# Two-layer transformer decoder with distance attention, experts and quantized feed-forward

A Trainium2 kernel in Tile, and a series of changes to it. Each change is traced through the code, then its result is given.

The kernel keeps the four batch items in the SBUF tiles `x0` to `x3` and runs six phases over them, each phase opening its own tile pools. In `l0_attn`, `distances` builds squared query-key distances for a pair of heads with TensorE matmuls into PSUM and VectorE writes into `wg`, `weights` turns them into inverse-square weights on ScalarE, and `mix` applies them to the values in `vt`, whose columns of ones also yield the row sums. `distances` runs two steps ahead of `mix`, so the pools bound how many `wg` and `gate` tiles can be live. `l1_attn` is a windowed attention in which each 128-token block after the first also reads the last 32 keys of the block in front, their values held in `vlow` and their weights in `pL`. Tile derives semaphore waits from the tile accesses, and a pool slot passes to its next tile once all accessors of the earlier tile are done.

## The inputs

The reference program's inputs, by name, type and shape:

~~~text
x: float32 [4, 512, 128]
ctx_1024: float32 [4, 32, 128]
mask_1xSxS2_ff0: float32 [1, 512, 32]
mask_BxS2_bf0: bool [4, 32]
L0_attn_W_in: float32 [128, 4096]
L0_attn_b_in: float32 [4096]
L0_attn_W_out: float32 [1024, 128]
L0_attn_b_out: float32 [128]
L0_xattn_kernel_q: float32 [1, 1, 128, 128]
L0_xattn_kernel_k: float32 [1, 1, 128, 128]
L0_xattn_kernel_v: float32 [1, 1, 128, 128]
L0_xattn_bias_q: float32 [128]
L0_xattn_bias_k: float32 [128]
L0_xattn_bias_v: float32 [128]
L0_ffn_q_w: float32 [128, 128]
L0_ffn_q_b: float32 [128]
L0_ffn_k_w: float32 [128, 64]
L0_ffn_k_b: float32 [64]
L0_ffn_v_w: float32 [128, 64]
L0_ffn_v_b: float32 [64]
L0_ffn_o_w: float32 [128, 128]
L0_ffn_o_b: float32 [128]
L0_ffn_router_w: float32 [128, 8]
L0_ffn_router_b: float32 [8]
L0_ffn_w1: float32 [8, 128, 256]
L0_ffn_b1: float32 [8, 256]
L0_ffn_w2: float32 [8, 256, 128]
L0_ffn_b2: float32 [8, 128]
L1_attn_wq: float32 [128, 1024]
L1_attn_wk: float32 [128, 1024]
L1_attn_wv: float32 [128, 1024]
L1_attn_wo: float32 [1024, 128]
L1_attn_q_norm_w: float32 [1024]
L1_attn_k_norm_w: float32 [1024]
L1_xattn_Wq: float32 [128, 128]
L1_xattn_bq: float32 [128]
L1_xattn_Wkv: float32 [128, 256]
L1_xattn_bkv: float32 [256]
L1_xattn_Wout: float32 [128, 128]
L1_xattn_bout: float32 [128]
L1_ffn_w_gate: float32 [352, 128]
L1_ffn_w_up: float32 [352, 128]
L1_ffn_w_down: float32 [128, 352]
~~~

## The kernel

This version passes the check below. Parts that the changes do not touch are left out, as marked.

~~~python
from contextlib import ExitStack
import concourse.bass as bass
import concourse.tile as tile
from concourse import mybir
from concourse.masks import make_identity
from concourse._compat import with_exitstack
FP = mybir.dt.float32
U8 = mybir.dt.uint8
I32 = mybir.dt.int32
AF = mybir.ActivationFunctionType
ALU = mybir.AluOpType
AX = mybir.AxisListType
PSUM = bass.MemoryType.PSUM
B, S, D = 4, 512, 128
NT = S // 128
SC = 32
H = 16
class Decoder:
    def __init__(self, ctx, tc, a, out):
        self.tc, self.nc, self.a, self.out = tc, tc.nc, a, out
        self.const = ctx.enter_context(tc.tile_pool(name="const", bufs=1))
        self.ln = ctx.enter_context(tc.tile_pool(name="ln", bufs=2))
        self.constants()
    def column(self, pool, src, n, name):
        t = pool.tile([n, 1], FP, name=name)
        self.nc.sync.dma_start(out=t, in_=src.rearrange("(p o) -> p o", o=1))
        return t
    def row(self, pool, src, n, name, parts=128):
        t = pool.tile([parts, n], FP, name=name)
        self.nc.scalar.dma_start(out=t, in_=src.partition_broadcast(parts))
        return t
    def matrix(self, pool, src, name):
        t = pool.tile(list(src.shape), FP, name=name)
        self.nc.sync.dma_start(out=t, in_=src)
        return t
    def constants(self):
        nc, c, a = self.nc, self.const, self.a
        self.x = []
        for b in range(B):
            t = c.tile([128, NT, D], FP, name=f"x{b}")
            nc.sync.dma_start(out=t, in_=a["x"][b].rearrange("(i p) d -> p i d", p=128))
            self.x.append(t)
        self.ident = c.tile([128, 128], FP, name="ident")
        make_identity(nc, self.ident)
        self.ones = c.tile([128, 128], FP, name="ones")
        nc.vector.memset(self.ones, 1.0)
        self.eps5 = c.tile([128, 1], FP, name="eps5")
        nc.vector.memset(self.eps5, 1e-5)
        self.eps4 = c.tile([128, 1], FP, name="eps4")
        nc.vector.memset(self.eps4, 1e-4)
        self.eps6 = c.tile([128, 1], FP, name="eps6")
        nc.vector.memset(self.eps6, 1e-6)
        ctx = c.tile([128, D], FP, name="ctx")
        nc.sync.dma_start(out=ctx, in_=a["ctx_1024"].rearrange("b s d -> (b s) d"))
        self.ctxT = c.tile([128, B * SC], FP, name="ctxT")
        with self.tc.tile_pool(name="ps_setup", bufs=1, space=PSUM) as ps:
            t = ps.tile([128, 128], FP, name="ctx_ps")
            nc.tensor.transpose(t, ctx, self.ident)
            nc.vector.tensor_copy(self.ctxT, t)
    def norm(self, b, xn):
        nc = self.nc
        st = self.ln.tile([128, NT, 6], FP, name="ln_st")
        mv = self.ln.tile([128, NT, 2], FP, name="ln_mv")
        rs = self.ln.tile([128, NT], FP, name="ln_rs")
# ... lines 65 to 69 left out
        for i in range(NT):
            nc.vector.tensor_scalar(
                xn[:, i, :], self.x[b][:, i, :], mv[:, i, 0:1], rs[:, i : i + 1], ALU.subtract, ALU.mult
            )
    def turn(self, psum_tile, xn, xnT):
        nc = self.nc
        for i in range(NT):
            nc.tensor.transpose(psum_tile[:, i * 128 : (i + 1) * 128], xn[:, i, :], self.ident)
        nc.vector.tensor_copy(xnT, psum_tile)
    def normed(self, b, pool, psum_pool):
        xn = pool.tile([128, NT, D], FP, name="xn")
        self.norm(b, xn)
        xnT = pool.tile([128, S], FP, name="xnT")
        t = psum_pool.tile([128, S], FP, name="pm")
        self.turn(t, xn, xnT)
        return xn, xnT
    def l0_attn(self):
        nc, tc, a = self.nc, self.tc, self.a
        with ExitStack() as ctx:
            pool = lambda name, bufs, **k: ctx.enter_context(tc.tile_pool(name=name, bufs=bufs, **k))
            wp = pool("a0w", 1)
            p1, p2, p3 = pool("a0p1", 1), pool("a0p2", 2), pool("a0p3", 3)
            pg = pool("a0g", 4)
            ps_s = pool("a0ps", 2, space=PSUM)
            ps_a = pool("a0pa", 2, space=PSUM)
            ps_m = pool("a0pm", 2, space=PSUM)
            wqk = wp.tile([128, H, 128], FP, name="wqk")
            wv = wp.tile([128, H * 64], FP, name="wv")
            wgate = wp.tile([128, H * 64], FP, name="wgate")
            src = a["L0_attn_W_in"].rearrange("d (h t) -> d h t", h=H)
            for q in range(4):
                nc.sync.dma_start(out=wqk[:, 4 * q : 4 * q + 4], in_=src[:, 4 * q : 4 * q + 4, 0:128])
            nc.sync.dma_start(out=wgate.rearrange("d (h e) -> d h e", h=H), in_=src[:, :, 192:256])
            nc.sync.dma_start(out=wv.rearrange("d (h e) -> d h e", h=H), in_=src[:, :, 128:192])
            w_out = wp.tile([128, 8, D], FP, name="w_out")
            nc.scalar.dma_start(out=w_out, in_=a["L0_attn_W_out"].rearrange("(r p) d -> p r d", p=128))
            b_in = a["L0_attn_b_in"]
            bqk = wp.tile([128, H], FP, name="bqk")
            nc.sync.dma_start(out=bqk, in_=b_in.rearrange("(h p) -> p h", p=256)[0:128, :])
            bg = wp.tile([128, 8], FP, name="bg")
            bgs = b_in.rearrange("(r u t e) -> u t e r", u=2, t=4, e=64)
            for u in range(2):
                nc.sync.dma_start(out=bg[64 * u : 64 * u + 64, :], in_=bgs[u, 3])
            vb = wp.tile([128, H, 64], FP, name="vb")
            nc.scalar.dma_start(
# ... lines 115 to 117 left out
            quarter = wp.tile([128, 1], FP, name="quarter")
            nc.vector.memset(quarter, 0.25)
            kxs = [wp.tile([128, S], FP, name=f"kx{n}") for n in range(3)]
            for t in kxs:
                nc.vector.memset(t[0:64, :], 1.0)
            vt = wp.tile([128, NT, 8, 192], FP, name="vt")
            for i in range(NT):
                nc.gpsimd.memset(vt[:, i, :, 64:128], 1.0)
            count = [0]
            xnTs = {}
            def distances(b, pr):
                if pr == 0:
                    _, xnTs[b] = self.normed(b, p2, ps_m)
                xnT = xnTs[b]
                wg = pg.tile([128, 2, NT, S], FP, name="wg")
                for u in range(2):
                    h = 2 * pr + u
                    ps = ps_m.tile([128, S], FP, name="pm")
                    nc.tensor.matmul(ps, lhsT=wqk[:, h, :], rhs=xnT, start=True, stop=True)
                    qq = p3.tile([128, S], FP, name="qq")
                    nc.scalar.activation(qq[0:64, :], ps[0:64, :], AF.Square, bias=bqk[0:64, h : h + 1])
                    nc.vector.tensor_scalar(qq[64:128, :], ps[0:64, :], bqk[0:64, h : h + 1], None, ALU.add)
                    kx = kxs[count[0] % 3]
                    count[0] += 1
                    nc.vector.tensor_scalar(
                        kx[64:128, :], ps[64:128, :], bqk[64:128, h : h + 1], -2.0, ALU.add, ALU.mult
                    )
                    ksq = p2.tile([128, S], FP, name="ksq")
                    nc.gpsimd.tensor_tensor(ksq[64:128, :], kx[64:128, :], kx[64:128, :], ALU.mult)
                    k2p = ps_m.tile([128, NT], FP, name="pm")
                    for k in range(NT):
                        nc.tensor.matmul(
                            k2p[:, k : k + 1],
                            lhsT=ksq[64:128, k * 128 : (k + 1) * 128],
                            rhs=quarter[64:128, :],
                            start=True,
                            stop=True,
                        )
                    k2 = p2.tile([128, NT], FP, name="k2")
                    nc.vector.tensor_copy(k2, k2p)
                    for kp in range(2):
                        sp = ps_s.tile([128, 2, S], FP, name="sp")
                        for e in range(2):
                            k = 2 * kp + e
                            nc.tensor.matmul(
                                sp[:, e, :], lhsT=kx[:, k * 128 : (k + 1) * 128], rhs=qq, start=True, stop=True
                            )
                        for e in range(2):
                            k = 2 * kp + e
                            nc.vector.tensor_scalar(
                                wg[:, u, k, :], sp[:, e, :], k2[:, k : k + 1], 0.0, ALU.add, ALU.max
                            )
                gp = ps_m.tile([128, S], FP, name="pm")
                nc.tensor.matmul(gp, lhsT=wgate[:, pr * 128 : (pr + 1) * 128], rhs=xnT, start=True, stop=True)
                gate = pg.tile([128, S], FP, name="gate")
                nc.scalar.activation(gate, gp, AF.Identity, bias=bg[:, pr : pr + 1])
                return wg, gate
            def weights(wg):
                nc.scalar.activation(wg, wg, AF.Sqrt)
                nc.scalar.activation(wg, wg, AF.Ln, bias=self.eps4)
                nc.scalar.activation(wg, wg, AF.Exp, scale=-2.0)
            def values(b):
                xnT = xnTs[b]
                for i in range(NT):
                    for f in range(2):
                        ps = ps_m.tile([128, 8, 64], FP, name="pm")
                        nc.tensor.matmul(
                            ps,
                            lhsT=xnT[:, i * 128 : (i + 1) * 128],
                            rhs=wv[:, f * 512 : (f + 1) * 512],
                            start=True,
                            stop=True,
                        )
                        for u in range(2):
                            nc.vector.tensor_tensor(
                                vt[:, i, 4 * f : 4 * f + 4, 128 * u : 128 * u + 64],
                                ps.rearrange("p (r u) e -> p r u e", u=2)[:, :, u, :],
                                vb[:, 8 * f : 8 * f + 8, :].rearrange("p (r u) e -> p r u e", u=2)[:, :, u, :],
                                ALU.add,
                            )
            def mix(pr, wg, gate, ht):
                rt = p2.tile([128, S], FP, name="rt")
                for u in range(2):
                    av = ps_a.tile([128, S], FP, name="av")
                    for k in range(NT):
                        nc.tensor.matmul(
                            av,
                            lhsT=vt[:, k, pr, 64 * u : 64 * u + 128],
                            rhs=wg[:, u, k, :],
                            start=(k == 0),
                            stop=(k == NT - 1),
                        )
                    o, s = 64 * u, 64 - 64 * u
                    nc.vector.tensor_scalar(rt[o : o + 64, :], av[s : s + 64, :], 1e-4, None, ALU.add)
                    nc.vector.tensor_tensor(ht[o : o + 64, pr, :], av[o : o + 64, :], gate[o : o + 64, :], ALU.mult)
                nc.vector.reciprocal(rt, rt)
                nc.gpsimd.tensor_tensor(ht[:, pr, :], ht[:, pr, :], rt, ALU.mult)
            def project(b, ht):
                x = self.x[b]
                nc.gpsimd.tensor_tensor(x, x, b_out.unsqueeze(1).to_broadcast([128, NT, D]), ALU.add)
                for i in range(NT):
                    ps = ps_m.tile([128, D], FP, name="pm")
                    for r in range(8):
                        nc.tensor.matmul(
                            ps,
                            lhsT=ht[:, r, i * 128 : (i + 1) * 128],
                            rhs=w_out[:, r, :],
                            start=(r == 0),
                            stop=(r == 7),
                        )
                    nc.vector.tensor_tensor(x[:, i, :], ps, x[:, i, :], ALU.add)
            steps = [(b, pr) for b in range(B) for pr in range(H // 2)]
            ready = [distances(*step) for step in steps[:2]]
            for n, (b, pr) in enumerate(steps):
                wg, gate = ready.pop(0)
                weights(wg)
                if pr == 0:
                    values(b)
                    ht = p1.tile([128, 8, S], FP, name="ht")
                if n + 2 < len(steps):
                    ready.append(distances(*steps[n + 2]))
                mix(pr, wg, gate, ht)
                if pr == H // 2 - 1:
                    project(b, ht)
    def l0_xattn(self):
        nc, tc, a = self.nc, self.tc, self.a
        with ExitStack() as ctx:
            pool = lambda name, bufs, **k: ctx.enter_context(tc.tile_pool(name=name, bufs=bufs, **k))
            wp, p2 = pool("x0w", 1), pool("x0p2", 2)
            ps_m = pool("x0pm", 6, space=PSUM)
            wq = self.matrix(wp, a["L0_xattn_kernel_q"][0, 0], "wq")
            wk = self.matrix(wp, a["L0_xattn_kernel_k"][0, 0], "wk")
            wv = self.matrix(wp, a["L0_xattn_kernel_v"][0, 0], "wv")
            bq = self.column(wp, a["L0_xattn_bias_q"], D, "bq")
            bk = self.column(wp, a["L0_xattn_bias_k"], D, "bk")
            bv = self.row(wp, a["L0_xattn_bias_v"], D, "bv", SC)
            mask = wp.tile([128, NT, SC], FP, name="mask")
            nc.scalar.dma_start(out=mask, in_=a["mask_1xSxS2_ff0"][0].rearrange("(i p) j -> p i j", p=128))
            mT = wp.tile([SC, S], FP, name="mT")
            t = ps_m.tile([SC, S], FP, name="pm")
            for i in range(NT):
                nc.tensor.transpose(t[:, i * 128 : (i + 1) * 128], mask[:, i, :], self.ident)
            nc.vector.tensor_copy(mT, t)
            kT = wp.tile([128, B * SC], FP, name="kT")
            t = ps_m.tile([128, B * SC], FP, name="pm")
            nc.tensor.matmul(t, lhsT=wk, rhs=self.ctxT, start=True, stop=True)
            nc.scalar.activation(kT, t, AF.Relu, bias=bk)
            vp = wp.tile([SC, B, D], FP, name="vp")
            t = ps_m.tile([SC, B, D], FP, name="pm")
            for b in range(B):
                nc.tensor.matmul(
                    t[:, b, :], lhsT=self.ctxT[:, b * SC : (b + 1) * SC], rhs=wv, start=True, stop=True
                )
            nc.vector.tensor_tensor(vp, t, bv.unsqueeze(1).to_broadcast([SC, B, D]), ALU.add)
            nc.vector.tensor_scalar(vp, vp, 0.0, None, ALU.max)
            for b in range(B):
                _, xnT = self.normed(b, p2, ps_m)
                t = ps_m.tile([128, S], FP, name="pm")
                nc.tensor.matmul(t, lhsT=wq, rhs=xnT, start=True, stop=True)
                qT = p2.tile([128, S], FP, name="qT")
                nc.scalar.activation(qT, t, AF.Relu, bias=bq)
                t = ps_m.tile([SC, S], FP, name="pm")
                nc.tensor.matmul(t, lhsT=kT[:, b * SC : (b + 1) * SC], rhs=qT, start=True, stop=True)
                lg = p2.tile([SC, S], FP, name="lg")
                nc.scalar.activation(lg, t, AF.Relu, scale=float(D) ** -0.5)
                nc.gpsimd.tensor_tensor(lg, lg, mT, ALU.add)
                t = ps_m.tile([128, NT, D], FP, name="pm")
                for i in range(NT):
                    nc.tensor.matmul(
                        t[:, i, :], lhsT=lg[:, i * 128 : (i + 1) * 128], rhs=vp[:, b, :], start=True, stop=True
                    )
                x = self.x[b]
                nc.vector.scalar_tensor_tensor(x, t, 0.0, x, ALU.max, ALU.add)
    def l0_ffn(self):
        nc, tc, a = self.nc, self.tc, self.a
        E = 8
        with ExitStack() as ctx:
            pool = lambda name, bufs, **k: ctx.enter_context(tc.tile_pool(name=name, bufs=bufs, **k))
# ... lines 296 to 299 left out
            qw = wp.tile([128, H, 32], FP, name="qw")
            kw = wp.tile([128, H, 32], FP, name="kw")
            vw = wp.tile([128, H, 32], FP, name="vw")
            ow = wp.tile([128, 4, D], FP, name="ow")
            qb = wp.tile([128, 4], FP, name="qb")
            kb = wp.tile([128, 4], FP, name="kb")
            vb = wp.tile([128, H, 32], FP, name="vb")
# ... lines 307 to 309 left out
            one4 = wp.tile([128, 1], FP, name="one4")
# ... lines 311 to 313 left out
            sel = wp.tile([128, 4, 32], FP, name="sel")
# ... lines 315 to 331 left out
            w1 = wp.tile([128, E, 256], FP, name="w1")
            nc.sync.dma_start(out=w1, in_=a["L0_ffn_w1"].rearrange("e d f -> d e f"))
            w2 = wp.tile([128, E, 2, D], FP, name="w2")
            nc.sync.dma_start(out=w2, in_=a["L0_ffn_w2"].rearrange("e (c p) d -> p e c d", p=128))
            b1 = wp.tile([128, E, 2], FP, name="b1")
            nc.scalar.dma_start(out=b1, in_=a["L0_ffn_b1"].rearrange("e (c p) -> p e c", p=128))
            b2 = self.matrix(wp, a["L0_ffn_b2"], "b2")
            order = wp.tile([128, E], FP, name="order")
            for e in range(E):
                nc.vector.memset(order[:, e : e + 1], float(E - e))
            mpads = [wp.tile([128, NT, 4, 32], FP, name=f"mpad{n}") for n in range(2)]
            for t in mpads:
                nc.gpsimd.memset(t, 0.0)
            def attention(b):
                xn, xnT = self.normed(b, p2, ps_m)
                qT = p2.tile([128, 4, S], FP, name="qT")
                kT = p2.tile([128, 4, S], FP, name="kT")
                for g in range(4):
                    for w, bias, dst in ((qw, qb, qT), (kw, kb, kT)):
                        t = ps_m.tile([128, S], FP, name="pm")
# ... lines 352 to 354 left out
                v = p2.tile([128, NT, H, 32], FP, name="v")
                for i in range(NT):
                    t = ps_m.tile([128, H, 32], FP, name="pm")
                    nc.tensor.matmul(t, lhsT=xnT[:, i * 128 : (i + 1) * 128], rhs=vw, start=True, stop=True)
                    nc.vector.tensor_tensor(v[:, i], t, vb, ALU.add)
                ao = p2.tile([128, 4, S], FP, name="ao")
                for g in range(4):
                    mpad = mpads[g % 2]
                    for i in range(NT):
                        for jp in range(2):
                            sp = ps_s.tile([128, 2, S], FP, name="sp")
# ... lines 366 to 377 left out
                    t = ps_m.tile([128, S], FP, name="pm")
# ... lines 379 to 382 left out
                    qa = p2.tile([128, S], FP, name="qa")
                    nc.vector.tensor_tensor(qa, t, qT[:, g, :], ALU.add)
                    o = ps_a.tile([128, S], FP, name="av")
                    for k in range(NT):
                        for jp in range(2):
                            sp = ps_s.tile([128, 2, S], FP, name="sp")
# ... lines 389 to 397 left out
                            pt = p3.tile([128, 2, S], FP, name="pt")
# ... lines 399 to 408 left out
                    osb = p2.tile([128, S], FP, name="osb")
                    nc.scalar.copy(osb, o)
                    t = ps_m.tile([128, S], FP, name="pm")
                    nc.tensor.matmul(t, lhsT=sel.rearrange("p j s -> p (j s)"), rhs=osb, start=True, stop=True)
                    rec = p2.tile([128, S], FP, name="rec")
                    nc.vector.reciprocal(rec, t)
                    nc.gpsimd.tensor_tensor(ao[:, g, :], osb, rec, ALU.mult)
                mT = p2.tile([128, S], FP, name="mT")
                t = ps_m.tile([128, S], FP, name="pm")
# ... lines 418 to 421 left out
            def route(mT):
                small = lambda name: p2.tile([128, NT, E], FP, name=name)
                one = lambda name: p2.tile([128, NT], FP, name=name)
                wide = lambda t: t.unsqueeze(2).to_broadcast([128, NT, E])
                t = ps_m.tile([128, NT, E], FP, name="pm")
# ... lines 427 to 435 left out
                nc.vector.tensor_tensor(p, p, wide(s), ALU.mult)
                def first(n):
                    best, key, o, km = one(f"r_b{n}"), small(f"r_k{n}"), small(f"r_o{n}"), one(f"r_km{n}")
                    nc.vector.tensor_reduce(best, p, AX.X, ALU.max)
                    nc.vector.tensor_tensor(key, p, wide(best), ALU.is_equal)
                    nc.vector.tensor_tensor(key, key, order.unsqueeze(1).to_broadcast([128, NT, E]), ALU.mult)
                    nc.vector.tensor_reduce(km, key, AX.X, ALU.max)
                    nc.vector.tensor_tensor(o, key, wide(km), ALU.is_equal)
                    return best, o
# ... lines 445 to 456 left out
            def experts(b, xn, mT, comb):
                t = ps_m.tile([E, S], FP, name="pm")
                for i in range(NT):
                    nc.tensor.transpose(t[:, i * 128 : (i + 1) * 128], comb[:, i, :], self.ident)
                cT = p2.tile([E, S], FP, name="cT")
                nc.vector.tensor_copy(cT, t)
                t = ps_a.tile([128, NT, D], FP, name="av")
                for i in range(NT):
                    nc.tensor.matmul(t[:, i, :], lhsT=cT[:, i * 128 : (i + 1) * 128], rhs=b2, start=True, stop=True)
                acc = p2.tile([128, NT, D], FP, name="acc")
                nc.vector.tensor_copy(acc, t)
                for e in range(E):
                    hp = ps_s.tile([128, 2, S], FP, name="sp")
                    h1 = p3.tile([128, 2, S], FP, name="pt")
# ... lines 471 to 475 left out
                    t = ps_a.tile([128, NT, D], FP, name="av")
# ... lines 477 to 485 left out
                    part = p2.tile([128, NT, D], FP, name="part")
# ... lines 487 to 495 left out
    def l1_attn(self):
        nc, tc, a = self.nc, self.tc, self.a
        NH, WIN, NEG = 8, 16, -1000000000.0
        KW = 160
        with ExitStack() as ctx:
            pool = lambda name, bufs, **k: ctx.enter_context(tc.tile_pool(name=name, bufs=bufs, **k))
# ... lines 502 to 508 left out
            wo = wp.tile([128, NH, D], FP, name="wo")
            nc.sync.dma_start(out=wo, in_=a["L1_attn_wo"].rearrange("(h p) d -> p h d", p=128))
            qn = wp.tile([128, NH], FP, name="qn")
            nc.scalar.dma_start(out=qn, in_=a["L1_attn_q_norm_w"].rearrange("(h p) -> p h", p=128))
            kn = wp.tile([128, NH], FP, name="kn")
            nc.scalar.dma_start(out=kn, in_=a["L1_attn_k_norm_w"].rearrange("(h p) -> p h", p=128))
            rel_i = wp.tile([128, KW], I32, name="rel_i")
            nc.gpsimd.iota(rel_i, pattern=[[1, KW]], base=-32, channel_multiplier=-1)
            rel = wp.tile([128, KW], FP, name="rel")
            nc.vector.tensor_copy(rel, rel_i)
            bias = wp.tile([128, NH, KW], FP, name="bias")
            for h in range(NH):
                nc.vector.tensor_scalar(bias[:, h, :], rel, 2.0**-h, None, ALU.mult)
            nc.gpsimd.affine_select(
                out=bias, in_=bias, pattern=[[0, NH], [-1, KW]], compare_op=ALU.is_ge, fill=NEG,
                base=32, channel_multiplier=1,
            )
            nc.gpsimd.affine_select(
                out=bias, in_=bias, pattern=[[0, NH], [1, KW]], compare_op=ALU.is_ge, fill=NEG,
                base=WIN - 32, channel_multiplier=-1,
            )
            for b in range(B):
                _, xnT = self.normed(b, p2, ps_m)
                qT = p1.tile([128, NH, S], FP, name="qT")
                kT = p1.tile([128, NH, S], FP, name="kT")
                for w, gain, dst in ((wq, qn, qT), (wk, kn, kT)):
                    ss = ps_q.tile([128, S], FP, name="ss")
                    for h in range(NH):
                        t = ps_m.tile([128, S], FP, name="pm")
                        nc.tensor.matmul(t, lhsT=w[:, h * 128 : (h + 1) * 128], rhs=xnT, start=True, stop=True)
                        sq = p2.tile([128, S], FP, name="sq")
                        nc.scalar.activation(sq, t, AF.Square)
                        nc.vector.tensor_copy(dst[:, h, :], t)
                        nc.tensor.matmul(ss, lhsT=self.ones, rhs=sq, start=(h == 0), stop=(h == NH - 1))
                    r = p2.tile([128, S], FP, name="r")
                    nc.scalar.activation(r, ss, AF.Sqrt, bias=self.eps6, scale=1.0 / (NH * 128))
                    nc.vector.reciprocal(r, r)
                    for h in range(NH):
                        nc.vector.scalar_tensor_tensor(
                            dst[:, h, :], dst[:, h, :], gain[:, h : h + 1], r, ALU.mult, ALU.mult
                        )
                v = p2.tile([128, NT, NH, 128], FP, name="v")
                for i in range(NT):
                    for f in range(2):
                        t = ps_m.tile([128, 4, 128], FP, name="pm")
                        nc.tensor.matmul(
                            t,
                            lhsT=xnT[:, i * 128 : (i + 1) * 128],
                            rhs=wv[:, f * 512 : (f + 1) * 512],
                            start=True,
# ... lines 559 to 561 left out
                vlow = p1.tile([32, NT - 1, NH, 128], FP, name="vlow")
                nc.sync.dma_start(out=vlow, in_=v[96:128, 0 : NT - 1])
                for i in range(NT):
                    c0 = 32 if i == 0 else 0
                    p = p2.tile([128, NH, KW], FP, name="p")
                    for f in range(2):
                        sp = ps_s.tile([128, 4, 256], FP, name="sp")
                        for u in range(4):
                            h = 4 * f + u
                            nc.tensor.matmul(
                                sp[:, u, c0:KW],
                                lhsT=qT[:, h, i * 128 : (i + 1) * 128],
                                rhs=kT[:, h, i * 128 - 32 + c0 : (i + 1) * 128],
# ... lines 575 to 577 left out
                        nc.vector.scalar_tensor_tensor(
                            p[:, 4 * f : 4 * f + 4, c0:KW],
                            sp[:, :, c0:KW],
                            128.0**-0.5,
                            bias[:, 4 * f : 4 * f + 4, c0:KW],
                            ALU.mult,
                            ALU.add,
                        )
                    pw = p[:, :, c0:KW]
                    wide = lambda t: t.unsqueeze(2).to_broadcast([128, NH, KW - c0])
                    m = p2.tile([128, NH], FP, name="m")
                    nc.vector.tensor_reduce(m, pw, AX.X, ALU.max)
                    nc.vector.tensor_tensor(pw, pw, wide(m), ALU.subtract)
                    nc.scalar.activation(pw, pw, AF.Exp)
                    nc.vector.tensor_reduce(m, pw, AX.X, ALU.add)
                    nc.vector.reciprocal(m, m)
                    nc.gpsimd.tensor_tensor(pw, pw, wide(m), ALU.mult)
                    pT = p2.tile([128, NH, 128], FP, name="pT")
                    for f in range(2):
                        t = ps_m.tile([128, 4, 128], FP, name="pm")
                        for u in range(4):
                            nc.tensor.transpose(t[:, u, :], p[:, 4 * f + u, 32:KW], self.ident)
                        nc.vector.tensor_copy(pT[:, 4 * f : 4 * f + 4, :], t)
                    if i:
                        pL = p2.tile([32, NH, 128], FP, name="pL")
                        for f in range(2):
                            t = ps_m.tile([32, 4, 128], FP, name="pm")
                            for u in range(4):
                                nc.tensor.transpose(t[:, u, :], p[:, 4 * f + u, 0:32], self.ident)
                            nc.vector.tensor_copy(pL[:, 4 * f : 4 * f + 4, :], t)
                    yT = p2.tile([128, NH, 128], FP, name="yT")
                    for f in range(2):
                        t = ps_m.tile([128, 4, 128], FP, name="pm")
                        for u in range(4):
                            h = 4 * f + u
                            nc.tensor.matmul(t[:, u, :], lhsT=v[:, i, h, :], rhs=pT[:, h, :], start=True, stop=i == 0)
                            if i:
                                nc.tensor.matmul(
                                    t[:, u, :],
                                    lhsT=vlow[:, i - 1, h, :],
                                    rhs=pL[:, h, :],
# ... lines 619 to 622 left out
                    t = ps_m.tile([128, D], FP, name="pm")
                    for h in range(NH):
                        nc.tensor.matmul(t, lhsT=yT[:, h, :], rhs=wo[:, h, :], start=(h == 0), stop=(h == NH - 1))
                    x = self.x[b]
                    nc.vector.tensor_tensor(x[:, i, :], t, x[:, i, :], ALU.add)
    def l1_xattn(self):
        nc, tc, a = self.nc, self.tc, self.a
        with ExitStack() as ctx:
            pool = lambda name, bufs, **k: ctx.enter_context(tc.tile_pool(name=name, bufs=bufs, **k))
# ... lines 632 to 640 left out
            m8 = wp.tile([128, B * SC], U8, name="m8")
            nc.scalar.dma_start(out=m8, in_=a["mask_BxS2_bf0"].rearrange("b j -> (b j)").partition_broadcast(128))
            mask = wp.tile([128, B, SC], FP, name="mask")
            nc.vector.tensor_copy(mask.rearrange("p b j -> p (b j)"), m8)
            nc.vector.tensor_scalar(mask, mask, -3.0e38, 3.0e38, ALU.mult, ALU.mult)
            hm = wp.tile([128, H], FP, name="hm")
            nc.gpsimd.memset(hm, 1.0)
            nc.gpsimd.affine_select(
                out=hm, in_=hm, pattern=[[-8, H]], compare_op=ALU.is_ge, fill=0.0, base=0, channel_multiplier=1
            )
            nc.gpsimd.affine_select(
                out=hm, in_=hm, pattern=[[8, H]], compare_op=ALU.is_ge, fill=0.0, base=7, channel_multiplier=-1
            )
            vm = wp.tile([128, 4, D], FP, name="vm")
            nc.gpsimd.memset(vm, 1.0)
            for r in range(4):
                q = vm[32 * r : 32 * r + 32]
                nc.gpsimd.affine_select(
                    out=q, in_=q, pattern=[[-32, 4], [1, D]], compare_op=ALU.is_ge, fill=0.0,
                    base=-8 * r, channel_multiplier=0,
                )
                nc.gpsimd.affine_select(
                    out=q, in_=q, pattern=[[32, 4], [-1, D]], compare_op=ALU.is_ge, fill=0.0,
                    base=8 * r + 7, channel_multiplier=0,
                )
            kT = wp.tile([128, B * SC], FP, name="kT")
            t = ps_m.tile([128, B * SC], FP, name="pm")
            nc.tensor.matmul(t, lhsT=wkv[:, 0:D], rhs=self.ctxT, start=True, stop=True)
            nc.scalar.activation(kT, t, AF.Identity, bias=bk)
            for b in range(B):
                kd = p2.tile([128, H, SC], FP, name="kd")
# ... lines 672 to 677 left out
                c4 = p2.tile([128, 4, SC], FP, name="c4")
                nc.vector.tensor_copy(c4, self.ctxT[:, b * SC : (b + 1) * SC].unsqueeze(1).to_broadcast([128, 4, SC]))
                t = ps_m.tile([128, D], FP, name="pm")
# ... lines 681 to 683 left out
                vr = p2.tile([128, D], FP, name="vr")
                nc.vector.tensor_tensor(vr, t, bv, ALU.add)
                vd = p2.tile([128, 4, D], FP, name="vd")
                nc.vector.tensor_tensor(vd, vr.unsqueeze(1).to_broadcast([128, 4, D]), vm, ALU.mult)
                _, xnT = self.normed(b, p2, ps_m)
                t = ps_m.tile([128, S], FP, name="pm")
                nc.tensor.matmul(t, lhsT=wq, rhs=xnT, start=True, stop=True)
                qT = p2.tile([128, S], FP, name="qT")
                nc.scalar.activation(qT, t, AF.Identity, bias=bq)
                pT = p2.tile([128, 4, S], FP, name="pT")
                for i in range(NT):
                    t = ps_m.tile([128, H, SC], FP, name="pm")
                    nc.tensor.matmul(t, lhsT=qT[:, i * 128 : (i + 1) * 128], rhs=kd, start=True, stop=True)
                    p = p3.tile([128, H, SC], FP, name="p")
# ... lines 698 to 701 left out
                    m = p3.tile([128, H], FP, name="m")
# ... lines 703 to 708 left out
                    t = ps_m.tile([128, 4, 128], FP, name="pm")
# ... lines 710 to 714 left out
                t = ps_m.tile([128, S], FP, name="pm")
                for g in range(4):
                    nc.tensor.matmul(t, lhsT=vd[:, g, :], rhs=pT[:, g, :], start=(g == 0), stop=(g == 3))
                yT = p2.tile([128, S], FP, name="yT")
                nc.scalar.copy(yT, t)
                t = ps_m.tile([128, NT, D], FP, name="pm")
# ... lines 721 to 725 left out
    def quantize(self, pool, src, n, parts, dst):
        nc = self.nc
        nb = n // 16
        full = lambda name: pool.tile([128, n], FP, name=f"{name}{n}")[0:parts]
        few = lambda name: pool.tile([128, nb], FP, name=f"{name}{n}")[0:parts]
# ... lines 731 to 749 left out
    def l1_ffn(self):
        nc, tc, a = self.nc, self.tc, self.a
        I = 352
        chunks = [(0, 128), (128, 128), (256, 96)]
        with ExitStack() as ctx:
            pool = lambda name, bufs, **k: ctx.enter_context(tc.tile_pool(name=name, bufs=bufs, **k))
# ... lines 756 to 758 left out
            for name in ("w_gate", "w_up"):
                wT[name] = wp.tile([128, I], FP, name=f"{name}T")
                t = ps_m.tile([128, I], FP, name="pm")
                for o, n in chunks:
                    raw = p2.tile([128, D], FP, name="w_raw")
                    nc.sync.dma_start(out=raw[0:n], in_=a[f"L1_ffn_{name}"][o : o + n, :])
                    wq = p2.tile([128, D], FP, name="w_q")
# ... lines 766 to 768 left out
            raw = p2.tile([128, I], FP, name="wd_raw")
            nc.sync.dma_start(out=raw, in_=a["L1_ffn_w_down"])
            wq = p2.tile([128, I], FP, name="wd_q")
            self.quantize(p2, raw, I, 128, wq)
            wd = wp.tile([128, 3, D], FP, name="wd")
            t = ps_m.tile([128, 3, D], FP, name="pm")
# ... lines 775 to 777 left out
            for b in range(B):
                xn = p2.tile([128, NT, D], FP, name="xn")
                self.norm(b, xn)
                xq = p2.tile([128, NT, D], FP, name="xq")
                self.quantize(p2, xn.rearrange("p i d -> p (i d)"), S, 128, xq.rearrange("p i d -> p (i d)"))
                xqT = p2.tile([128, S], FP, name="xqT")
                t = ps_m.tile([128, S], FP, name="pm")
                self.turn(t, xq, xqT)
                y = p2.tile([128, NT, D], FP, name="y")
                for i in range(NT):
                    gp = ps_m.tile([128, I], FP, name="pm")
                    up = ps_m.tile([128, I], FP, name="pm")
                    tok = xqT[:, i * 128 : (i + 1) * 128]
                    nc.tensor.matmul(gp, lhsT=tok, rhs=wT["w_gate"], start=True, stop=True)
                    nc.tensor.matmul(up, lhsT=tok, rhs=wT["w_up"], start=True, stop=True)
                    h = p2.tile([128, I], FP, name="h")
                    nc.scalar.activation(h, gp, AF.Silu)
                    nc.vector.tensor_tensor(h, up, h, ALU.mult)
                    hq = p2.tile([128, I], FP, name="hq")
                    self.quantize(p2, h, I, 128, hq)
                    hT = p2.tile([128, 3, D], FP, name="hT")
                    t = ps_m.tile([128, 3, D], FP, name="pm")
                    for c, (o, n) in enumerate(chunks):
                        nc.tensor.transpose(t[0:n, c, :], hq[:, o : o + n], self.ident)
                    nc.scalar.copy(hT[:, 0:2, :], t[:, 0:2, :])
                    nc.scalar.copy(hT[0:96, 2, :], t[0:96, 2, :])
                    t = ps_m.tile([128, D], FP, name="pm")
                    for c, (o, n) in enumerate(chunks):
                        nc.tensor.matmul(t, lhsT=hT[0:n, c, :], rhs=wd[0:n, c, :], start=(c == 0), stop=(c == 2))
                    nc.vector.tensor_tensor(y[:, i, :], t, self.x[b][:, i, :], ALU.add)
                nc.sync.dma_start(out=self.out[b].rearrange("(i p) d -> p i d", p=128), in_=y)
PHASES = ("l0_attn", "l0_xattn", "l0_ffn", "l1_attn", "l1_xattn", "l1_ffn")
@with_exitstack
def kernel_body(ctx: ExitStack, tc: tile.TileContext, a: dict, out: bass.AP):
    k = Decoder(ctx, tc, a, out)
    for phase in PHASES:
        getattr(k, phase)()
_INS = [
# ... lines 816 to 826 left out
def kernel(**inputs):
    import numpy as _np
    import concourse.bacc as _bacc
    import concourse.tile as _tile
# ... lines 831 to 834 left out
    for name in _INS:
        v = _np.ascontiguousarray(inputs[name])
        arrays[f"in_{name}_dram"] = v
        aps[name] = nc.dram_tensor(f"in_{name}_dram", v.shape, _mybir.dt.from_np(v.dtype), kind="ExternalInput").ap()
    out = nc.dram_tensor("out_0_dram", (B, S, D), FP, kind="ExternalOutput").ap()
    with _tile.TileContext(nc) as tc:
        kernel_body(tc, aps, out)
    r = _run(nc, [arrays], core_ids=[0])
    return r.results[0]["out_0_dram"]
~~~

## The check

Each version is built for the chip and then run in the instruction-level simulator with its race detector on. The run must end, and the outputs must be finite and agree with the reference within bounds. A version can fail by a data race (a PSUM bank conflict among them), a semaphore race, a deadlock, NaN or inf, wrong values, a read of memory that it has not written, or a refusal by the build. The simulator fills memory that was never written with NaN and refuses most reads of bytes that still belong to an earlier tile. Tile gives a tile its slot at its first write; tiles of one tag take their slots in the order in which the code first writes them, while other ready work may be reordered; a deadlock over slots is found when the kernel is built.

## Change 1, to the kernel above

~~~diff
--- before.py
+++ after.py
@@ -125,13 +125,14 @@
                 nc.gpsimd.memset(vt[:, i, :, 64:128], 1.0)
             count = [0]
             xnTs = {}
-            def distances(b, pr):
-                if pr == 0:
+            def distances(b, g):
+                if g == 0:
                     _, xnTs[b] = self.normed(b, p2, ps_m)
                 xnT = xnTs[b]
-                wg = pg.tile([128, 2, NT, S], FP, name="wg")
-                for u in range(2):
-                    h = 2 * pr + u
+                wg = p2.tile([128, 4, NT, S], FP, name="wg")
+                gates = []
+                for u in range(4):
+                    h = 4 * g + u
                     ps = ps_m.tile([128, S], FP, name="pm")
                     nc.tensor.matmul(ps, lhsT=wqk[:, h, :], rhs=xnT, start=True, stop=True)
                     qq = p3.tile([128, S], FP, name="qq")
@@ -167,15 +168,20 @@
                             nc.vector.tensor_scalar(
                                 wg[:, u, k, :], sp[:, e, :], k2[:, k : k + 1], 0.0, ALU.add, ALU.max
                             )
-                gp = ps_m.tile([128, S], FP, name="pm")
-                nc.tensor.matmul(gp, lhsT=wgate[:, pr * 128 : (pr + 1) * 128], rhs=xnT, start=True, stop=True)
-                gate = pg.tile([128, S], FP, name="gate")
-                nc.scalar.activation(gate, gp, AF.Identity, bias=bg[:, pr : pr + 1])
-                return wg, gate
+                    if u % 2 == 0:
+                        gp = ps_m.tile([128, S], FP, name="pm")
+                        nc.tensor.matmul(gp, lhsT=wgate[:, h * 64 : (h + 2) * 64], rhs=xnT, start=True, stop=True)
+                        gate = pg.tile([128, S], FP, name="gate")
+                        nc.scalar.activation(gate, gp, AF.Identity, bias=bg[:, h // 2 : h // 2 + 1])
+                        gates.append(gate)
+                return wg, gates
             def weights(wg):
-                nc.scalar.activation(wg, wg, AF.Sqrt)
-                nc.scalar.activation(wg, wg, AF.Ln, bias=self.eps4)
-                nc.scalar.activation(wg, wg, AF.Exp, scale=-2.0)
+                for u in range(4):
+                    nc.scalar.activation(wg[:, u], wg[:, u], AF.Sqrt)
+                for u in range(4):
+                    nc.scalar.activation(wg[:, u], wg[:, u], AF.Ln, bias=self.eps4)
+                for u in range(4):
+                    nc.scalar.activation(wg[:, u], wg[:, u], AF.Exp, scale=-2.0)
             def values(b):
                 xnT = xnTs[b]
                 for i in range(NT):
@@ -195,23 +201,27 @@
                                 vb[:, 8 * f : 8 * f + 8, :].rearrange("p (r u) e -> p r u e", u=2)[:, :, u, :],
                                 ALU.add,
                             )
-            def mix(pr, wg, gate, ht):
-                rt = p2.tile([128, S], FP, name="rt")
-                for u in range(2):
-                    av = ps_a.tile([128, S], FP, name="av")
-                    for k in range(NT):
-                        nc.tensor.matmul(
-                            av,
-                            lhsT=vt[:, k, pr, 64 * u : 64 * u + 128],
-                            rhs=wg[:, u, k, :],
-                            start=(k == 0),
-                            stop=(k == NT - 1),
-                        )
-                    o, s = 64 * u, 64 - 64 * u
-                    nc.vector.tensor_scalar(rt[o : o + 64, :], av[s : s + 64, :], 1e-4, None, ALU.add)
-                    nc.vector.tensor_tensor(ht[o : o + 64, pr, :], av[o : o + 64, :], gate[o : o + 64, :], ALU.mult)
-                nc.vector.reciprocal(rt, rt)
-                nc.gpsimd.tensor_tensor(ht[:, pr, :], ht[:, pr, :], rt, ALU.mult)
+            def mix(b, g, wg, gates, ht):
+                for r in range(2):
+                    pr = 2 * g + r
+                    rt = p2.tile([128, S], FP, name="rt")
+                    for u in range(2):
+                        av = ps_a.tile([128, S], FP, name="av")
+                        for k in range(NT):
+                            nc.tensor.matmul(
+                                av,
+                                lhsT=vt[:, k, pr, 64 * u : 64 * u + 128],
+                                rhs=wg[:, 2 * r + u, k, :],
+                                start=(k == 0),
+                                stop=(k == NT - 1),
+                            )
+                        o, s = 64 * u, 64 - 64 * u
+                        nc.vector.tensor_scalar(rt[o : o + 64, :], av[s : s + 64, :], 1e-4, None, ALU.add)
+                        nc.vector.tensor_tensor(
+                            ht[o : o + 64, pr, :], av[o : o + 64, :], gates[r][o : o + 64, :], ALU.mult
+                        )
+                    nc.vector.reciprocal(rt, rt)
+                    nc.gpsimd.tensor_tensor(ht[:, pr, :], ht[:, pr, :], rt, ALU.mult)
             def project(b, ht):
                 x = self.x[b]
                 nc.gpsimd.tensor_tensor(x, x, b_out.unsqueeze(1).to_broadcast([128, NT, D]), ALU.add)
@@ -226,18 +236,18 @@
                             stop=(r == 7),
                         )
                     nc.vector.tensor_tensor(x[:, i, :], ps, x[:, i, :], ALU.add)
-            steps = [(b, pr) for b in range(B) for pr in range(H // 2)]
-            ready = [distances(*step) for step in steps[:2]]
-            for n, (b, pr) in enumerate(steps):
-                wg, gate = ready.pop(0)
+            steps = [(b, g) for b in range(B) for g in range(4)]
+            ready = distances(*steps[0])
+            for n, (b, g) in enumerate(steps):
+                wg, gates = ready
                 weights(wg)
-                if pr == 0:
+                if g == 0:
                     values(b)
                     ht = p1.tile([128, 8, S], FP, name="ht")
-                if n + 2 < len(steps):
-                    ready.append(distances(*steps[n + 2]))
-                mix(pr, wg, gate, ht)
-                if pr == H // 2 - 1:
+                if n + 1 < len(steps):
+                    ready = distances(*steps[n + 1])
+                mix(b, g, wg, gates, ht)
+                if g == 3:
                     project(b, ht)
     def l0_xattn(self):
         nc, tc, a = self.nc, self.tc, self.a
~~~

The change makes each step of `l0_attn` handle four heads instead of two, moves `wg` from `pg` to the two slots of `p2`, applies the activations per head, and shortens the lookahead to one step. Two things are to be checked: whether the `wg` and `gate` slots suffice for every tile live between `distances` and `mix`, and whether each gate in `gates` belongs to the head pair that `mix` indexes.

`ready = distances(*steps[n + 1])` stands before `mix(b, g, wg, gates, ht)`, so two `wg` tiles are live there, those of steps n and n+1, and `p2` has two slots. The tile of step n+1 takes the slot of step n-1, whose last readers, the matmuls with `rhs=wg[:, 2 * r + u, k, :]`, stand one iteration earlier. A step makes two gates, so four are live in the four slots of `pg`, and step n+1 reuses those of step n-1. Every slot wait points to earlier code, so no circle forms. Two slots of 32 KiB take the 64 KiB that four of 16 KiB took.

`gates.append(gate)` runs at u = 0 and 2, where h is 4g and 4g+2. The columns `h * 64 : (h + 2) * 64` hold heads h and h+1, and `h // 2` is 2g, then 2g+1. In `mix`, `pr = 2 * g + r` selects the same pair as `gates[r]`. Index `2 * r + u` of `wg` is head 4g+2r+u, which is head 2pr+u, so weights, values and gate agree.

Verdict: it passes the check.

Result: the version passed the check.

## Change 2, on top of change 1

~~~diff
--- before.py
+++ after.py
@@ -137,7 +137,7 @@
                     nc.tensor.matmul(ps, lhsT=wqk[:, h, :], rhs=xnT, start=True, stop=True)
                     qq = p3.tile([128, S], FP, name="qq")
                     nc.scalar.activation(qq[0:64, :], ps[0:64, :], AF.Square, bias=bqk[0:64, h : h + 1])
-                    nc.vector.tensor_scalar(qq[64:128, :], ps[0:64, :], bqk[0:64, h : h + 1], None, ALU.add)
+                    nc.scalar.activation(qq[64:128, :], ps[0:64, :], AF.Identity, bias=bqk[0:64, h : h + 1])
                     kx = kxs[count[0] % 3]
                     count[0] += 1
                     nc.vector.tensor_scalar(
@@ -569,8 +569,12 @@
                             stop=True,
                         )
                         nc.scalar.copy(v[:, i, 4 * f : 4 * f + 4, :], t)
-                vlow = p1.tile([32, NT - 1, NH, 128], FP, name="vlow")
-                nc.sync.dma_start(out=vlow, in_=v[96:128, 0 : NT - 1])
+                vlow = p1.tile([128, NT - 1, 2, 128], FP, name="vlow")
+                for j in range(4):
+                    nc.sync.dma_start(
+                        out=vlow[32 * j : 32 * j + 32],
+                        in_=v[96:128, 0 : NT - 1].rearrange("p i (f j) d -> p i f j d", j=4)[:, :, :, j, :],
+                    )
                 for i in range(NT):
                     c0 = 32 if i == 0 else 0
                     p = p2.tile([128, NH, KW], FP, name="p")
@@ -601,20 +605,28 @@
                     nc.scalar.activation(pw, pw, AF.Exp)
                     nc.vector.tensor_reduce(m, pw, AX.X, ALU.add)
                     nc.vector.reciprocal(m, m)
-                    nc.gpsimd.tensor_tensor(pw, pw, wide(m), ALU.mult)
+                    pm = p2.tile([128, NH, 128], FP, name="pm")
+                    nc.gpsimd.tensor_tensor(pm, p[:, :, 32:KW], m.unsqueeze(2).to_broadcast([128, NH, 128]), ALU.mult)
+                    if i:
+                        pl = p2.tile([128, NH * 32], FP, name="pl")
+                        nc.gpsimd.tensor_tensor(
+                            pl.rearrange("p (h k) -> p h k", k=32),
+                            p[:, :, 0:32],
+                            m.unsqueeze(2).to_broadcast([128, NH, 32]),
+                            ALU.mult,
+                        )
                     pT = p2.tile([128, NH, 128], FP, name="pT")
                     for f in range(2):
                         t = ps_m.tile([128, 4, 128], FP, name="pm")
                         for u in range(4):
-                            nc.tensor.transpose(t[:, u, :], p[:, 4 * f + u, 32:KW], self.ident)
+                            nc.tensor.transpose(t[:, u, :], pm[:, 4 * f + u, :], self.ident)
                         nc.vector.tensor_copy(pT[:, 4 * f : 4 * f + 4, :], t)
                     if i:
-                        pL = p2.tile([32, NH, 128], FP, name="pL")
+                        pL = p2.tile([128, 2, 128], FP, name="pL")
+                        t = ps_m.tile([128, 2, 128], FP, name="pm")
                         for f in range(2):
-                            t = ps_m.tile([32, 4, 128], FP, name="pm")
-                            for u in range(4):
-                                nc.tensor.transpose(t[:, u, :], p[:, 4 * f + u, 0:32], self.ident)
-                            nc.vector.tensor_copy(pL[:, 4 * f : 4 * f + 4, :], t)
+                            nc.tensor.transpose(t[:, f, :], pl[:, f * 128 : (f + 1) * 128], self.ident)
+                        nc.vector.tensor_copy(pL, t)
                     yT = p2.tile([128, NH, 128], FP, name="yT")
                     for f in range(2):
                         t = ps_m.tile([128, 4, 128], FP, name="pm")
@@ -624,8 +636,8 @@
                             if i:
                                 nc.tensor.matmul(
                                     t[:, u, :],
-                                    lhsT=vlow[:, i - 1, h, :],
-                                    rhs=pL[:, h, :],
+                                    lhsT=vlow[32 * u : 32 * u + 32, i - 1, f, :],
+                                    rhs=pL[32 * u : 32 * u + 32, f, :],
                                     start=False,
                                     stop=True,
                                 )
@@ -844,6 +856,8 @@
     arrays, aps = {}, {}
     for name in _INS:
         v = _np.ascontiguousarray(inputs[name])
+        if v.dtype == _np.bool_:
+            v = v.view(_np.uint8)
         arrays[f"in_{name}_dram"] = v
         aps[name] = nc.dram_tensor(f"in_{name}_dram", v.shape, _mybir.dt.from_np(v.dtype), kind="ExternalInput").ap()
     out = nc.dram_tensor("out_0_dram", (B, S, D), FP, kind="ExternalOutput").ap()
~~~

The change moves the lower `qq` write to the scalar engine, packs `vlow` and `pL` by heads across partitions, normalizes into `pm` and `pl`, and views boolean inputs as bytes. Two things are to be checked: whether the 32-partition slices of `vlow` and `pL` hold matching heads and keys at legal matmul start partitions, and whether `qq[64:128, :]` gets the right bias from `bqk[0:64]`.

The DMAs put head 4f+j of `v[96:128, 0 : NT - 1]` at partitions 32j to 32j+31 of `vlow`. Column 32h+k of `pl` becomes row 32u+k of `pL[:, f, :]` for h = 4f+u. Heads and keys match, and the starts 0, 32, 64 and 96 are each legal alone. For `qq[64:128, :]`, Identity adds `bqk[0:64, h : h + 1]` to `ps[0:64, :]` on 64 channels, the same sum as the vector add.

What decides is where those slices write. `t` is `[128, 4, 128]` fp32, 2 KiB per partition, one PSUM bank. The start partition of `lhsT` sets the row tile, so at i = 1, f = 0 the `vlow` matmul of u = 0 runs on row tile 0 and that of u = 1 on row tile 32. Both write 128 columns of that bank on all 128 partitions.

Between them stands only the `v` matmul of u = 1. No wait on the first separates them; program order on TensorE starts and ends matmuls in order, but lets those of different row tiles of one tiling mode run at the same time. The Trainium skill, in "PSUM — Partial Sum Buffer", says different row tiles may not access one bank together, and software must synchronize them. This pair races.

Verdict: it fails with a data race.

Result: the version failed with a data race.

~~~text
PsumBankConflict: PSUM bank conflict (core 0): PE WRITE(pm_6393) and the earlier PE WRITE(pm_6393) both use PSUM bank 5, partitions 0-31, and nothing orders them: the earlier instruction is PE instruction #2495 and engine PE is only synchronized with PE instructions through #2489. PSUM collision: two Tensor Engine matmuls from different row tiles (stationary operands at SBUF partitions 0 and 32, tiling mode 32x128) write the same PSUM bank quadrant (partitions 0-127 and 0-127) without ordering. The PE array runs different row tiles of one tiling mode concurrently; on trn2 this is NRT error 1004 (PSUM_COLLISION) at 4 or more fp32 columns per matmul and silently wrong sums at 1-2 columns. Order the two with a semaphore wait, or put them on different banks. (neuron-cc's scheduler fences such pairs, in a pass concourse does not run; Tile serializes the accesses to each PSUM bank.)
[cut]
~~~

## Change 3, on top of change 1

~~~diff
--- before.py
+++ after.py
@@ -137,7 +137,7 @@
                     nc.tensor.matmul(ps, lhsT=wqk[:, h, :], rhs=xnT, start=True, stop=True)
                     qq = p3.tile([128, S], FP, name="qq")
                     nc.scalar.activation(qq[0:64, :], ps[0:64, :], AF.Square, bias=bqk[0:64, h : h + 1])
-                    nc.vector.tensor_scalar(qq[64:128, :], ps[0:64, :], bqk[0:64, h : h + 1], None, ALU.add)
+                    nc.scalar.activation(qq[64:128, :], ps[0:64, :], AF.Identity, bias=bqk[0:64, h : h + 1])
                     kx = kxs[count[0] % 3]
                     count[0] += 1
                     nc.vector.tensor_scalar(
~~~

The change computes `qq[64:128, :]` with a scalar-engine Identity activation instead of a vector-engine add, within the four-head `distances`. Two things are to be checked: whether an activation reading `ps` and `bqk` at partitions 0 to 63 may write partitions 64 to 127 with the same values, and whether the added scalar-engine work keeps an order in which the slots of `qq`, `ps` and `wg` are all freed.

The activation reads `ps[0:64, :]` and `bqk[0:64, h : h + 1]` and writes `qq[64:128, :]`. By the Trainium skill, "SBUF — State Buffer", each operand has its own start address and the instruction carries one count of active channels, here 64. Channel p reads partition p and writes partition 64+p. Identity with unit scale gives `ps` plus the bias, which is what the vector add gave. The Square fills rows 0 to 63, so all 128 rows of `qq` are written before the `sp` matmuls read them.

On ScalarE the code order is `weights` of step n, then the `qq` writes of step n+1. `weights` waits for the `wg` writes of step n and, for its bias, the memset of `eps4`, which all stand earlier. The `qq` writes wait for the `ps` matmul and for a slot: `qq` has three, and the fourth head needs the first head's `sp` matmuls, earlier code. `ps` is freed by two activations and the `kx` write, all in front of the tiles that need its slot. The slot for `wg` of step n+1 is freed by `mix` of step n-1, also earlier code. Every wait points backwards, so all slots are freed.

Verdict: it passes the check.

Result: the version passed the check.
